# A change to a kernel

A Trainium2 kernel in Tile. Each change is traced through the code before it is run; then its result is given, and at the end why.

## The inputs

The reference program's inputs, by name, type and shape:

~~~text
x: float32 [16, 128, 256]
ctx_512: float32 [16, 128, 128]
itok_BxS2xS_0_7: int32 [16, 128, 128]
L0_attn_Wq: float32 [256, 256]
L0_attn_bq: float32 [256]
L0_attn_Wk: float32 [256, 256]
L0_attn_bk: float32 [256]
L0_attn_Wv: float32 [256, 256]
L0_attn_bv: float32 [256]
L0_attn_Wo: float32 [256, 256]
L0_attn_bo: float32 [256]
L0_xattn_proj_in: float32 [8, 512, 256]
L0_xattn_proj_out: float32 [8, 256, 512]
L0_ffn_weight: float32 [256, 256]
~~~

## The kernel

This version passes the check below.

~~~python
import math
from contextlib import ExitStack
import concourse.bass as bass
import concourse.tile as tile
from concourse import mybir
from concourse.bass import ts
from concourse.masks import make_identity
from concourse._compat import with_exitstack
F32 = mybir.dt.float32
BF16 = mybir.dt.bfloat16
I32 = mybir.dt.int32
AF = mybir.ActivationFunctionType
ALU = mybir.AluOpType
AX = mybir.AxisListType
P = 128
MASKED = -1e30
TAKEN = -3e38
MAGIC = 12582912.0
def view(ap, offset, dims):
    return bass.AP(ap.tensor, ap.offset + offset, [ap.ap[0], *dims])
@with_exitstack
def decoder_kernel(ctx: ExitStack, tc: tile.TileContext, i: dict, out: bass.AP):
    nc = tc.nc
    NB, S, D = 16, 128, 256
    NH, DH, TOPK = 16, 16, 32
    E, DFF = 8, 512
    SIZES = (1, 1, 2, 2, 2, 2, 2, 2, 2)
    SUBS = (1, 2, 2, 2, 2, 2, 2, 2, 2)
    HALF = S // 2
    FIRST = [sum(SIZES[:t]) for t in range(len(SIZES))]
    NT = len(SIZES)
    TB = max(SIZES)
    T = TB * S
    DC = D // P
    FIRST_UNITS = DC * SUBS[0]
    FC = DFF // P
    HC = NH // DC
    HG = HC // 2
    NQ = S // 32
    SCALE = 1.0 / (DH ** 0.5)
    const = ctx.enter_context(tc.tile_pool(name="const", bufs=1))
    wts = ctx.enter_context(tc.tile_pool(name="wts", bufs=1))
    b1 = ctx.enter_context(tc.tile_pool(name="b1", bufs=1))
    b2 = ctx.enter_context(tc.tile_pool(name="b2", bufs=2))
    b3 = ctx.enter_context(tc.tile_pool(name="b3", bufs=3))
    PS = bass.MemoryType.PSUM
    ps = ctx.enter_context(tc.tile_pool(name="ps", bufs=4, space=PS))
    psh = ctx.enter_context(tc.tile_pool(name="psh", bufs=2, space=PS))
    pso = ctx.enter_context(tc.tile_pool(name="pso", bufs=2, space=PS))
    ctx.enter_context(tc.manual_schedule(engines={e.engine for e in (nc.tensor, nc.vector, nc.scalar, nc.gpsimd)}))
    def psum(name, dtype=F32):
        return ps.tile([P, 512], dtype, tag="ps", name=name)
    def early(t, name, pool):
        if t > 3:
            return psum(name)
        if pool is psh:
            return pool.tile([P, 2, T], F32, tag="ph", name=name).rearrange("p w s -> p (w s)")
        return pool.tile([P, 512], F32, tag="po", name=name)
    def tokens(t):
        return slice(FIRST[t] * S, (FIRST[t] + SIZES[t]) * S)
    def load_T(t, q):
        xT = b3.tile([P, DC, T], F32, tag="xT", name=f"xT{t}")
        q.dma_start(xT[:, :, : SIZES[t] * S], i["xT"][:, tokens(t)].rearrange("(c p) s -> p c s", p=P))
        return xT
    def load_half(xT, t):
        src = i["xT"][:, : 2 * S].rearrange("(c p) (b h s) -> h c p b s", p=P, b=2, h=2)
        for c in range(DC):
            nc.sync.dma_start(view(xT[:, c], t * HALF, [[S, 2], [1, HALF]]), src[t, c])
    def load_x(t):
        x = b3.tile([P, TB, D], F32, tag="x", name=f"x{t}")
        if t < 2:
            for b in range(2):
                nc.sync.dma_start(x[ts(b, HALF), 0], i["x"][b * S + t * HALF : b * S + (t + 1) * HALF, :])
        else:
            nc.sync.dma_start(x[:, : SIZES[t]], i["x"][tokens(t), :].rearrange("(b p) d -> p b d", p=P))
        return x
    def load(t, q):
        return load_T(t, q), load_x(t)
    def load_gates(t):
        n, bs = SIZES[t], slice(FIRST[t], FIRST[t] + SIZES[t])
        w = b3.tile([P, TB, S], F32, tag="ctx", name=f"ctx{t}")
        k = b3.tile([P, TB, S], I32, tag="tok", name=f"tok{t}")
        for a, name in ((w, "ctx_512"), (k, "itok")):
            if t < 2:
                nc.sync.dma_start(
                    a[:, 0].rearrange("k (b s) -> k b s", b=2), i[name][:2, :, ts(t, HALF)].rearrange("b k s -> k b s")
                )
            else:
                nc.sync.dma_start(a[:, :n], i[name][bs].rearrange("b k s -> k b s"))
        return w, k
    def weight(name, loads):
        w = wts.tile([P, DC, D], F32, tag=name, name=name)
        src = i[name].rearrange("(c p) o -> p c o", p=P)
        for q, cols in loads:
            q.dma_start(w[:, :, cols], src[:, :, cols])
        return w
    wqT = weight("WqT", [(nc.scalar, ts(0, P))])
    xT0 = b3.tile([P, DC, T], F32, tag="xT", name="xT0")
    load_half(xT0, 0)
    wkT = weight("WkT", [(nc.sync, ts(0, P))])
    bq = const.tile([P, DC], F32, name="bq")
    bk = const.tile([P, DC], F32, name="bk")
    nc.scalar.dma_start(bq, i["bq"])
    nc.scalar.dma_start(bk, i["bk"])
    nc.scalar.preload_act_table_set("natural_log_exp_and_others")
    for w, name in ((wqT, "WqT"), (wkT, "WkT")):
        nc.sync.dma_start(w[:, :, ts(1, P)], i[name].rearrange("(c p) o -> p c o", p=P)[:, :, ts(1, P)])
    load_half(xT0, 1)
    loaded = xT0, load_x(0)
    wvT = weight("WvT", [(nc.sync, slice(0, D))])
    next_loaded = xT0, load_x(1)
    bo = const.tile([P, D], F32, name="bo")
    nc.sync.dma_start(bo, i["bo"].partition_broadcast(P))
    third_loaded = load(2, nc.sync)
    bv = const.tile([P, DC], F32, name="bv")
    with nc.allow_non_contiguous_dma(reason="one row"):
        nc.sync.dma_start(bv, i["bv"].rearrange("(c p) -> p c", p=P))
    woT = weight("WoT", [(nc.sync, slice(0, D))])
    wf = wts.tile([P, DC, D], F32, tag="Wf", name="Wf")
    nc.sync.dma_start(wf, i["Wf"].rearrange("(c p) o -> p c o", p=P))
    gates0 = load_gates(0)
    hada = wts.tile([P, P], F32, name="hada")
    w_in = wts.tile([P, E, DC, DFF], F32, name="w_in")
    w_out = wts.tile([P, E, FC, D], F32, name="w_out")
    def load_experts(es):
        for e in es:
            nc.sync.dma_start(w_in[:, e], i["w_in"][e].rearrange("(c p) d -> p c d", p=P))
            nc.sync.dma_start(w_out[:, e], i["w_out"][e].rearrange("(c p) d -> p c d", p=P))
    hm8 = const.tile([P, HC], F32, name="hm8")
    nc.gpsimd.memset(hm8, 1.0)
    for base, step in ((0, 1), (DH - 1, -1)):
        nc.gpsimd.affine_select(
            out=hm8, in_=hm8, compare_op=ALU.is_ge, fill=0.0, base=base, pattern=[[-DH * step, HC]],
            channel_multiplier=step,
        )
    hmask = const.tile([P, HG], F32, name="hmask")
    nc.gpsimd.tensor_tensor(hmask, hm8[:, :HG], hm8[:, HG:], ALU.add)
    cm4 = b2.tile([P, S], F32, tag="junk", name="cm4").rearrange("p (h k) -> p h k", h=HG)
    nc.gpsimd.memset(cm4, 0.0)
    nc.gpsimd.affine_select(
        out=cm4, in_=cm4, compare_op=ALU.is_ge, fill=MASKED, base=0, pattern=[[-32, HG], [-1, 32]], channel_multiplier=1
    )
    nc.gpsimd.affine_select(
        out=cm4, in_=cm4, compare_op=ALU.is_ge, fill=0.0, base=0, pattern=[[-32, HG], [0, 32]], channel_multiplier=1
    )
    cmask = const.tile([P, 32], F32, name="cmask")
    ident = const.tile([P, P], F32, name="ident")
    make_identity(nc, ident)
    ident16 = const.tile([P, P], BF16, name="ident16")
    nc.gpsimd.tensor_copy(ident16, ident)
    def buffers(shape, n, name):
        return [const.tile(shape, F32, name=f"{name}{k}") for k in range(n)]
    kTs = buffers([P, TB, 2, S], 5, "kT")
    pTs = buffers([P, HC, S], 2, "pT")
    vms = buffers([P, NH // 2, 3 * DH], 6, "vm")
    qblks = buffers([P, TB, NQ, HG, 32], 4, "qblk")
    def odd(vm):
        return vm[:, :, DH : 2 * DH]
    zero = const.tile([P, 1], F32, name="zero")
    nc.vector.memset(zero, 0.0)
    mask16 = b1.tile([P, TB, D], BF16, tag="qi", name="mask16").rearrange("p b d -> p (b d)")[:, : 3 * P]
    nc.vector.memset(mask16, 0.0)
    for z in (kTs[0][:, :, :, :HALF], kTs[1][:, :, :, :HALF]):
        nc.vector.memset(z, 0.0)
    nc.vector.tensor_reduce(cmask, cm4.rearrange("p h k -> p k h"), AX.X, ALU.add)
    for at, step in ((32, HALF), (2 * P, 32)):
        nc.gpsimd.tensor_copy(
            view(mask16, at, [[step, 4], [1, 32]]), cmask.unsqueeze(1).to_broadcast([P, 4, 32])
        )
    for z in (odd(vms[0]), odd(vms[1])):
        nc.vector.memset(z, 0.0)
    nc.vector.memset(pTs[0], 0.0)
    for z in (
        kTs[0][:, :, :, HALF:], qblks[0][:, 1], kTs[1][:, :, :, HALF:], qblks[1][:, 1],
        kTs[2], qblks[2], kTs[3], qblks[3], kTs[4],
    ):
        nc.gpsimd.memset(z, 0.0)
    def zeros_later(zs):
        for z in zs:
            nc.scalar.copy(z, zero.unsqueeze(2).to_broadcast(list(z.shape)))
    ROW = 640
    PLACE = {(0, 3): 0, (1, 3): 128, (0, 2): 256, (0, 0): 352, (1, 2): 384, (1, 0): 480, (0, 1): 512, (1, 1): 576}
    BLOCKS = [(0, 0), (1, 0), (0, 1), (1, 1), (0, 2), (1, 2), (0, 3), (1, 3)]
    WHOLE = [(PLACE[g, j], 32 * (j + 1)) for g, j in BLOCKS], 2, [(0, 352), (384, 256)], [(6, 2), (2, 2), (4, 2), (0, 2)]
    EARLY = [(2 * P + 32 * k, 32) for k in range(4)] + [(HALF * k, HALF) for k in range(4)], 4, [(0, 2 * P)], [(4, 4), (0, 4)]
    LATE = [(256, 96), (352, 96), (0, P), (P, P)], 0, [(0, 448)], [(2, 2), (0, 2)]
    NEWTON = 0.5 ** (1 / 3)
    eps = const.tile([P, 1], F32, name="eps")
    nc.vector.memset(eps, 1e-5)
    log_n = const.tile([P, 1], F32, name="log_n")
    nc.vector.memset(log_n, math.log(NEWTON))
    def root_begin(mv, n, name, eng):
        var = b2.tile([P, TB], F32, tag="var", name=f"var_{name}")[:, :n]
        eng.tensor_scalar(var, mv[:, :n, 1], 1e-5, None, ALU.add)
        rstd = b2.tile([P, TB], F32, tag="rstd", name=f"rstd_{name}")[:, :n]
        nc.scalar.activation(rstd, mv[:, :n, 1], AF.Ln, bias=eps)
        nc.scalar.activation(rstd, rstd, AF.Exp, scale=-0.5, bias=log_n)
        return var, rstd
    def root_end(var, rstd, n, eng):
        for b in range(n):
            r = rstd[:, b : b + 1]
            eng.tensor_scalar(var[:, b : b + 1], var[:, b : b + 1], r, r, ALU.mult, ALU.mult)
            eng.tensor_scalar(r, var[:, b : b + 1], 1.5 / NEWTON, r, ALU.subtract, ALU.mult)
    def norm(dst, src, name, eng=nc.gpsimd):
        n = src.shape[1]
        mv = b2.tile([P, TB, 2], F32, tag="mv", name=f"mv_{name}")
        for b in range(n):
            st = b2.tile([P, 6], F32, tag="st", name=f"st_{name}_{b}")
            nc.vector.bn_stats(st, src[:, b])
            nc.vector.bn_aggr(mv[:, b], st)
        var, rstd = root_begin(mv, n, name, eng)
        yield
        if name[0] == "e":
            yield
        root_end(var, rstd, n, eng)
        if eng is nc.gpsimd:
            yield
        for b in range(n):
            nc.vector.tensor_scalar(
                dst[:, b], src[:, b], mv[:, b, 0:1], rstd[:, b : b + 1], ALU.subtract, ALU.mult
            )
    def queries_keys(t, c, xT):
        n = SIZES[t]
        pps = [early(t, f"pqk{t}_{c}", psh).rearrange("p (w s) -> p w s", w=2)] * 2
        if (t, c) == (0, 0):
            pps = [pps[0], psum("pk").rearrange("p (w s) -> p w s", w=2)]
        for j, w in enumerate((wqT, wkT)):
            for cc in range(DC):
                nc.tensor.matmul(
                    pps[j][:, j, : n * S], w[:, cc, ts(c, P)],
                    view(xT[:, cc], t * HALF, [[S, 2], [1, HALF]]) if t < 2 else xT[:, cc], start=cc == 0, stop=cc == DC - 1
                )
        k = (max(t, 1) - 1) * DC + c
        kT, qblk = kTs[k % len(kTs)], qblks[k % len(qblks)]
        if t < 2:
            qblk = qblk.rearrange("p b m h q -> p (b m) h q")
        parts, n = (slice(t * HALF, (t + 1) * HALF), 2) if t < 2 else (slice(0, S), n)
        blocks = slice(NQ * t, NQ * (t + 1))
        m = 2 if t < 2 else NQ
        ins = None
        if (t, c) == (0, 0):
            for h in range(HG):
                nc.vector.tensor_scalar(
                    qblk[:, blocks, h], pps[0][:, 0, :S].rearrange("p (m q) -> p m q", q=32),
                    bq[:, c : c + 1], hmask[:, h : h + 1], ALU.add, ALU.mult,
                )
        else:
            qT = b2.tile([P, TB, S], F32, tag="qT", name=f"qT{t}_{c}").rearrange("p b s -> p (b s)")[:, : n * m * 32]
            ins = nc.scalar.activation(qT, pps[0][:, 0, : n * m * 32], AF.Identity, bias=bq[:, c : c + 1])
        for g in range(2):
            rows = ts(g, 64)
            ins = nc.scalar.activation(
                kT[rows, :n, g, parts], pps[1][rows, 1, : n * m * 32].rearrange("p (b s) -> p b s", b=n), AF.Identity,
                bias=bk[rows, c : c + 1],
            )
        if (t, c) == (0, 1):
            for h in range(HG):
                src = qT.rearrange("p (m q) -> p m q", q=32)
                if h % 2:
                    nc.scalar.activation(qblk[:, blocks, h], src, AF.Copy, scale=hmask[:, h : h + 1])
                else:
                    ins = nc.gpsimd.tensor_scalar(qblk[:, blocks, h], src, hmask[:, h : h + 1], None, ALU.mult)
        elif t == 1:
            for h in range(HC):
                ins = nc.sync.dma_start(
                    qblk[ts(h, DH), blocks, h % HG], qT[ts(h, DH)].rearrange("p (m q) -> p m q", q=32)
                )
        elif t > 1:
            for h in range(HC):
                ins = nc.sync.dma_start(
                    qblk[ts(h, DH), :n, :, h % HG].rearrange("p b m q -> p (b m) q"),
                    qT[ts(h, DH)].rearrange("p (b m q) -> p (b m) q", b=n, q=32),
                )
        return qblk, kT, ins
    def values(t, xT, x):
        for b in range(SIZES[t] if t else 2):
            pv = early(t, f"pv{t}_{b}", pso)
            for c in range(DC):
                nc.tensor.matmul(pv[:, :D], xT[:, c, ts(b, S)], wvT[:, c], start=c == 0, stop=c == DC - 1)
            ins = nc.scalar.copy(
                view(vms[(FIRST[t] + b) % len(vms)], 0, [[3 * DH, 8], [2 * DH, 2], [1, DH]]),
                pv[:, :D].rearrange("p (g h d) -> p g h d", g=8, h=2),
            )
    def residual(t):
        x = inputs[t][1]
        for b in range(SIZES[t]):
            nc.gpsimd.tensor_tensor(x[:, b], x[:, b], bo, ALU.add)
    def attn_scores(n, qblk, kT, b):
        t = units[n][0]
        def block(b, j):
            return (qblk[:, b, j] if t > 1 else qblk[:, NQ * t + 2 * b + j % 2]).rearrange("p h q -> p (h q)")
        if t == 0:
            part = psum(f"ps_{n}")
            nc.tensor.matmul(part[:, : 3 * P], ident16, mask16, start=True, stop=False)
            for b in range(2):
                for j, at, step in ((1, P * b, HALF), (0, 2 * P + HALF * b, 32)):
                    ins = nc.tensor.matmul(
                        view(part, at, [[step, 2], [1, 32 * (j + 1)]]), block(b, j),
                        kT[:, b, :, : 32 * (j + 1)], start=False, stop=b == 1 and j == 0,
                    )
            return part, ins
        sc = b2.tile([P, ROW], F32, tag="sc", name=f"sc{n}")
        if t == 1:
            part = psum(f"ps_{n}")
            for j, at, step in ((3, 0, P), (2, 256, 96)):
                ins = nc.tensor.matmul(
                    view(part, at, [[step, 2], [1, 32 * (j + 1)]]), block(b, j),
                    kT[:, b, :, : 32 * (j + 1)], start=True, stop=True,
                )
            nc.scalar.copy(sc[:, :448], part[:, :448])
            for at, step in ((96, P), (320, 96)):
                d = view(sc, at, [[step, 2], [1, 32]])
                nc.gpsimd.tensor_tensor(d, d, cmask.unsqueeze(1).to_broadcast([P, 2, 32]), ALU.add)
            return sc, ins
        parts = [psum(f"ps{k}_{n}") for k in range(2)]
        for j in (3, 2, 1, 0):
            at, step = PLACE[0, j] % 512, PLACE[1, j] - PLACE[0, j]
            ins = nc.tensor.matmul(
                view(parts[PLACE[0, j] // 512], at, [[step, 2], [1, 32 * (j + 1)]]),
                block(b, j), kT[:, b, :, : 32 * (j + 1)], start=True, stop=True,
            )
        for k, cols in enumerate((slice(0, 512), slice(512, ROW))):
            nc.scalar.copy(sc[:, cols], parts[k][:, : cols.stop - cols.start])
        for at, step, count, width in ((320, 128, 2, 2), (96, 128, 2, 1), (544, 64, 2, 1)):
            d = view(sc, at, [[step, count], [32, width], [1, 32]] if width > 1 else [[step, count], [1, 32]])
            m = cmask.unsqueeze(1).to_broadcast([P, count * width, 32])
            if width > 1:
                m = cmask.unsqueeze(1).unsqueeze(1).to_broadcast([P, count, width, 32])
            nc.gpsimd.tensor_tensor(d, d, m, ALU.add)
        return sc, ins
    weights, mids = {}, {}
    def attn_weights(n, sc):
        wk = b3.tile([P, ROW], F32, tag="wk", name=f"wk{n}")
        ex = b2.tile([P, ROW], F32, tag="ex", name=f"ex{n}")
        weights[n] = wk
        blocks, short, _, _ = kind = (EARLY, LATE, WHOLE)[min(units[n][0], 2)]
        count, half = len(blocks), len(blocks) // 2
        def keys(m):
            return slice(blocks[m][0], sum(blocks[m]))
        if kind is WHOLE:
            nc.gpsimd.memset(wk[:, keys(1)], 0.0)
        m8 = b2.tile([P, len(BLOCKS), TOPK], F32, tag="m8", name=f"m8{n}")[:, :count]
        nb = b2.tile([P, len(BLOCKS)], F32, tag="nb", name=f"nb{n}")[:, :count]
        z = b2.tile([P, len(BLOCKS)], F32, tag="z", name=f"z{n}")[:, :count]
        d8 = b2.tile([P, len(BLOCKS) - 2, TOPK], F32, tag="d8", name=f"d8{n}")[:, : count - short]
        def exponentials(ms):
            for m in ms:
                nc.scalar.activation(
                    ex[:, keys(m)], sc[:, keys(m)], AF.Exp, bias=nb[:, m : m + 1], scale=SCALE,
                    accum_out=z[:, m : m + 1] if m < short else None,
                )
        late = n == FIRST_UNITS
        for r in range(TOPK // 8):
            left = wk if r else sc
            for m in range(0 if r == 0 else short, count):
                nc.vector.max(m8[:, m, ts(r, 8)], left[:, keys(m)])
            if r == 0:
                nc.vector.tensor_scalar(nb, m8[:, :, 0], -SCALE, None, ALU.mult)
            if r == TOPK // 8 - 1:
                (nc.gpsimd if 3 < n <= LAST[2] else nc.vector).tensor_tensor(
                    d8, m8[:, short:], m8[:, short:, 0:1].to_broadcast([P, count - short, TOPK]), ALU.subtract
                )
                nc.scalar.activation(d8, d8, AF.Exp, scale=SCALE)
            yield
            if r == 1 + late:
                exponentials(range(half))
            if r == 2:
                exponentials(range(half, count))
            for m in range(short, count):
                nc.vector.match_replace(wk[:, keys(m)], m8[:, m, ts(r, 8)], left[:, keys(m)], TAKEN)
            yield
        unfinished[n] = wk, ex, z, d8, kind
        if n not in lag:
            attn_finish(n)
        yield
    unfinished = {}
    def attn_finish(n):
        wk, ex, z, d8, (blocks, short, spans, groups) = unfinished.pop(n)
        nc.vector.tensor_reduce(z[:, short:], d8, AX.X, ALU.add)
        rz = b2.tile([P, len(BLOCKS)], F32, tag="rz", name=f"rz{n}")[:, : len(blocks)]
        nc.vector.reciprocal(rz, z)
        for at, size in spans:
            cols = slice(at, at + size)
            nc.vector.scalar_tensor_tensor(wk[:, cols], wk[:, cols], TAKEN, ex[:, cols], ALU.is_equal, ALU.mult)
        for m, k in groups:
            (at, size), src = blocks[m], ex if m < short else wk
            dims = [[blocks[m + 1][0] - at, k], [1, size]]
            (nc.vector if n == 1 and m else nc.gpsimd).tensor_tensor(
                view(wk, at, dims), view(src, at, dims), rz[:, m : m + k].unsqueeze(2).to_broadcast([P, k, size]), ALU.mult
            )
    def attn_turn(n):
        p = weights.pop(n)
        big = psum(f"pta{n}")
        mid = mids[n] = psum(f"ptb{n}")
        t = units[n][0]
        pT = pTs[n % len(pTs)]
        if t == 0:
            for k in range(3):
                nc.tensor.transpose(big[:, ts(k, P)], p[:, ts(k, P)], ident)
            for g in range(2):
                nc.scalar.copy(
                    view(pT[:HALF, HG * g], 32, [[HALF, 2], [S, HG], [1, 32]]),
                    big[ts(g, HALF), : 2 * P].rearrange("p (b h q) -> p b h q", b=2, q=32),
                )
                for b in range(2):
                    nc.scalar.copy(
                        pT[:32, ts(g, HG), b * HALF : b * HALF + 32],
                        big[ts(2 * b + g, 32), 2 * P : 3 * P].rearrange("p (h q) -> p h q", q=32),
                    )
            return
        if t == 1:
            for k, (at, size) in enumerate(LATE[0]):
                nc.tensor.transpose(big[:size, ts(k, P)], p[:, at : at + size], ident)
            for rows, cols, q in ((96, slice(0, 256), HALF), (P, slice(256, 512), 96)):
                nc.scalar.copy(pT[:rows, :, q : q + 32], big[:rows, cols].rearrange("p (h q) -> p h q", q=32))
            return
        for k, at in enumerate((256, 384, 0, 128)):
            nc.tensor.transpose(big[:, ts(k, P)], p[:, at : at + P], ident)
        nc.tensor.transpose(mid[:, :P], p[:, 512 : 512 + P], ident)
        for rows, src, heads, q in (
            (96, big[0:96, 0:256], slice(0, 8), 64),
            (32, big[96:128, 0:256], slice(0, 8), 0),
            (128, big[:, 256:512], slice(0, 8), 96),
            (64, mid[0:64, :P], slice(0, 4), 32),
            (64, mid[64:128, :P], slice(4, 8), 32),
        ):
            nc.scalar.copy(pT[0:rows, heads, q : q + 32], src.rearrange("p (h q) -> p h q", q=32))
    def attn_apply(n, oT, c, b):
        pT, t = pTs[n % len(pTs)], units[n][0]
        av = mids.pop(n)[:, P : P + S]
        if t == 0:
            parts = [(k, ts(k, HALF), k * HALF) for k in range(2)]
        else:
            parts = [(b, slice(HALF, S), b * HALF) if t == 1 else (FIRST[t] + b, slice(0, S), b * S)]
        for k_b, (batch, qs, _) in enumerate(parts):
            vm = vms[batch % len(vms)]
            size = S if t > 1 else HALF
            for k in range(2):
                for g in range(4):
                    h = 2 * g + k
                    nc.tensor.matmul(
                        av[ts(g, 32), k_b * size : (k_b + 1) * size],
                        vm[:, c * HC // 2 + g, k * DH : (k + 2) * DH], pT[:, h, qs], start=k == 0, stop=k == 1,
                    )
        size = sum(S if t > 1 else HALF for _ in parts)
        to = parts[0][2]
        nc.scalar.activation(oT[:, c, to : to + size], av[:, :size], AF.Identity, bias=bv[:, c : c + 1])
    def attn_end(t, oT, x):
        n = SIZES[t]
        r = b1.tile([P, TB, D], F32, tag="r", name=f"r1_{t}")
        py = psum(f"py{t}").rearrange("p (b d) -> p b d", b=TB)
        for b in range(n):
            for c in range(DC):
                nc.tensor.matmul(py[:, b], oT[:, c, ts(b, S)], woT[:, c], start=c == 0, stop=c == DC - 1)
        yield
        nc.vector.scalar_tensor_tensor(r[:, :n], py[:, :n], -1.0, x[:, :n], ALU.mult, ALU.subtract)
        x1 = b2.tile([P, TB, D], F32, tag="x1", name=f"x1_{t}")
        yield from norm(x1[:, :n], r[:, :n], f"a{t}", nc.vector)
        yield
        todo.append((t, x1, transposed(t, x1)))
    def transposed(t, x1):
        n = SIZES[t]
        x1T = b2.tile([P, DC, T], F32, tag="x1T", name=f"x1T{t}")
        pt = psum(f"px1{t}").rearrange("p (c s) -> p c s", c=DC)
        for b in range(n):
            for c in range(DC):
                nc.tensor.transpose(pt[:, c, ts(b, S)], x1[:, b, ts(c, P)], ident)
        nc.scalar.copy(x1T[:, :, : n * S], pt[:, :, : n * S])
        return x1T
    gates = {}
    gating, summed = {}, {}
    def token_gates(t):
        summed[t] = -1
        n, (w, tok) = SIZES[t], gate_inputs.pop(t)
        wt = b1.tile([P, 2, TB, S], F32, tag="wt", name=f"wt{t}")
        tf = wt[:, 1]
        nc.gpsimd.tensor_copy(tf[:, :n], tok[:, :n])
        yield
        pg = psum(f"pg{t}").rearrange("p (a b s) -> p a b s", a=2, b=TB)
        for b in range(n):
            nc.tensor.transpose(pg[:, 0, b], w[:, b], ident)
            nc.tensor.transpose(pg[:, 1, b], tf[:, b], ident)
        nc.scalar.copy(wt[:, :, :n], pg[:, :, :n])
        gates[t] = gate = b2.tile([P, TB, E], F32, tag="gate", name=f"gate{t}")
        yield
        for e in range(E):
            for b in range(n):
                junk = b2.tile([P, S], F32, tag="junk", name=f"junk{t}_{b}_{e}")
                nc.vector.scalar_tensor_tensor(
                    junk, wt[:, 1, b], float(e), wt[:, 0, b], ALU.is_equal, ALU.mult,
                    accum_out=gate[:, b, e : e + 1],
                )
            summed[t] = e
            yield
    def experts(t, x1, x1T, acc):
        n = SIZES[t]
        up_cost, down_cost = 0.2 + 0.8 * n, 1.8
        def down(e, hT, bs=range(n)):
            while summed[t] < e:
                next(gating[t])
            part = None
            if t < NT - 1:
                part = b2.tile([P, TB, D], F32, tag="part", name=f"part{t}_{e}")
            for b in bs:
                po = pso.tile([P, 512], F32, tag="po", name=f"po{t}_{e}_{b}")[:, :D]
                for f in range(FC):
                    nc.tensor.matmul(
                        po, hT[:, f, ts(b, S)], w_out[:, e, f], start=f == 0, stop=f == FC - 1
                    )
                if t == NT - 1:
                    nc.vector.scalar_tensor_tensor(
                        acc[:, b], po, gates[t][:, b, e : e + 1], (acc if e else x1)[:, b], ALU.mult, ALU.add
                    )
                else:
                    nc.scalar.activation(part[:, b], po, AF.Copy, scale=gates[t][:, b, e : e + 1])
                yield down_cost
            if t < NT - 1:
                sums.append(lambda: nc.gpsimd.tensor_tensor(
                    acc[:, :n], (acc if e else x1)[:, :n], part[:, :n], ALU.add
                ))
        waiting, sums, ends, tiles = None, [], [], {}
        if t == NT - 1:
            hada_n = b2.tile([P, P], F32, tag="junk", name="hada_n")
            nc.sync.dma_start(hada_n, i["hada"][P:, P:])
        def last_steps(order):
            for k in order:
                next(ends[k], None)
        for e in range(E):
            hT = b2.tile([P, FC, T], F32, tag="hT", name=f"hT{t}_{e}")
            for k in range(FC // 2):
                ph = psh.tile([P, 2, T], F32, tag="ph", name=f"ph{t}_{e}_{k}")
                for f in range(2):
                    for c in range(DC):
                        nc.tensor.matmul(
                            ph[:, f, : n * S], w_in[:, e, c, ts(2 * k + f, P)], x1T[:, c, : n * S],
                            start=c == 0, stop=c == DC - 1,
                        )
                ins = nc.scalar.activation(hT[:, ts(k, 2), : n * S], ph[:, :, : n * S], AF.Relu)
                if k == 1 and sums:
                    sums.pop(0)()
                yield up_cost
            if t == NT - 1 and e == E - 1:
                for b in range(n):
                    for k, one in enumerate((waiting, (e, hT))):
                        yield from down(*one, [b])
                        last_steps([0] * b)
                    ends.append(last_ffn(t, b, acc, tiles, hada_n))
                    last_steps([b])
                last_steps((0, 1, 0, 1, 0, 1, 1, 0, 1, 1, 0, 1) if n == 2 else [0] * 7)
                return
            if waiting:
                yield from down(*waiting)
            waiting = (e, hT)
        yield from down(*waiting)
        for add in sums:
            add()
    def cost(n):
        return E * (2 * (0.2 + 0.8 * n) + 1.8 * n)
    wfT = wts.tile([P, DC, D], BF16, name="wfT")
    wfs = wts.tile([P, D], F32, name="wfs")
    def ternary():
        for c in range(DC):
            s = b2.tile([P, 1], F32, tag="ws", name=f"ws{c}")
            up = b1.tile([P, D], F32, tag="t1", name=f"wup{c}")
            nc.scalar.activation(up, wf[:, c], AF.Abs, accum_out=s)
            nc.gpsimd.tensor_scalar(s, s, 1.0 / D, 1e-5, ALU.mult, ALU.max)
            half = b2.tile([P, 2], F32, tag="wrs", name=f"wrs{c}")
            for k, f in enumerate((0.5, -0.5)):
                nc.gpsimd.tensor_scalar(half[:, k : k + 1], s, f, None, ALU.mult)
            nc.gpsimd.tensor_scalar(up, wf[:, c], half[:, 0:1], None, ALU.is_gt)
            lo = b1.tile([P, D], F32, tag="t2", name=f"wlo{c}")
            nc.gpsimd.tensor_scalar(lo, wf[:, c], half[:, 1:2], None, ALU.is_lt)
            tern = b2.tile([P, D], BF16, tag="tern", name=f"tern{c}")
            nc.gpsimd.tensor_tensor(tern, up, lo, ALU.subtract)
            yield
            yield
            pt = psum(f"pwf{c}", BF16)
            for k in range(DC):
                nc.tensor.transpose(pt[:, ts(k, P)], tern[:, ts(k, P)], ident16)
            nc.scalar.copy(wfT[:, :, ts(c, P)], pt[:, :D].rearrange("p (c s) -> p c s", c=DC))
            pw = psum(f"pws{c}")
            nc.tensor.matmul(pw[:, :P], s.to_broadcast([P, P]), ident, start=True, stop=True)
            nc.scalar.copy(wfs[:, ts(c, P)], pw[:, :P])
        yield
    FFN_STEPS = 19
    def tmp(name, tag, dtype=F32):
        return b1.tile([P, TB, D], dtype, tag=tag, name=name)
    def product(y, pf, s, x2, n, eng):
        for b in range(n):
            nc.vector.scalar_tensor_tensor(y[:, b], pf[:, b], s[:, b : b + 1], wfs, ALU.mult, ALU.mult)
        eng.tensor_tensor(x2, y, x2, ALU.add)
    def pairs(a, c, half):
        n = a.shape[1]
        return view(a, c * half, [[2 * half, n * D // (2 * half)], [1, half]])
    def ffn(t, acc):
        n = 2 if t == 1 else SIZES[t]
        x2 = tmp(f"x2_{t}", "x2")[:, :n]
        yield from norm(x2, acc[:, :n], f"e{t}", nc.vector if t < 3 else nc.gpsimd)
        yield
        xh = x2
        for k in range(8):
            from_, xh, half = xh, tmp(f"xh{t}_{k}", ("t1", "xh")[k % 2])[:, :n], P >> k
            for c, op in enumerate((ALU.add, ALU.subtract)):
                nc.gpsimd.tensor_tensor(pairs(xh, c, half), pairs(from_, 0, half), pairs(from_, 1, half), op)
            yield
        s = b2.tile([P, TB], F32, tag="qs", name=f"qs{t}")[:, :n]
        nc.vector.tensor_reduce(s, xh, AX.X, ALU.max, apply_absolute_value=True)
        nc.vector.tensor_scalar(s, s, 16 * 1e-5, 1.0 / 7.0, ALU.max, ALU.mult)
        rs = b2.tile([P, TB], F32, tag="qrs", name=f"qrs{t}")[:, :n]
        nc.vector.reciprocal(rs, s)
        nc.gpsimd.tensor_scalar(s, s, 1.0 / 16.0, None, ALU.mult)
        q = tmp(f"q{t}", "t1")[:, :n]
        for b in range(n):
            nc.vector.tensor_scalar(q[:, b], xh[:, b], rs[:, b : b + 1], MAGIC, ALU.mult, ALU.add)
        qi = tmp(f"qi{t}", "qi", BF16)[:, :n]
        nc.vector.tensor_scalar(qi, q, MAGIC, 7.0, ALU.subtract, ALU.min)
        yield
        pq = psum(f"pq{t}", BF16).rearrange("p (b d) -> p b d", b=TB)
        for b in range(n):
            for c in range(DC):
                nc.tensor.transpose(pq[:, b, ts(c, P)], qi[:, b, ts(c, P)], ident16)
        qT = tmp(f"qiT{t}", "qiT", BF16)[:, :n]
        nc.scalar.copy(qT, pq[:, :n])
        yield
        pf = psum(f"pf{t}").rearrange("p (b d) -> p b d", b=TB)
        for b in range(n):
            for c in range(DC):
                nc.tensor.matmul(pf[:, b], qT[:, b, ts(c, P)], wfT[:, c], start=c == 0, stop=c == DC - 1)
        yield
        y = tmp(f"y{t}", "t2")[:, :n]
        product(y, pf, s, x2, n, nc.gpsimd)
        yield
        yield from norm(y, x2, f"f{t}")
        if t == 1:
            for b in range(2):
                nc.sync.dma_start(out[ts(b, S), :].rearrange("(h p) d -> p h d", h=2), y[ts(b, HALF)])
        else:
            nc.sync.dma_start(out[tokens(t), :].rearrange("(b p) d -> p b d", p=P), y)
        yield
    def last_ffn(t, b, acc, tiles, hada_n):
        tag = f"{t}_{b}"
        def part(name, tag, dtype=F32):
            if name not in tiles:
                tiles[name] = tmp(f"{name}{t}", tag, dtype)
            return tiles[name][:, b]
        def norm_begin(src, name):
            mv = b2.tile([P, TB, 2], F32, tag="mv", name=f"mv_{name}{tag}")
            st = b2.tile([P, 6], F32, tag="st", name=f"st_{name}{tag}")
            nc.vector.bn_stats(st, src)
            nc.vector.bn_aggr(mv[:, 0], st)
            return mv[:, 0], root_begin(mv, 1, f"{name}{tag}", nc.vector)
        mv, (var, w) = norm_begin(acc[:, b], "e")
        xm = part("xm", "t1")
        nc.vector.tensor_scalar(xm, acc[:, b], mv[:, 0:1], None, ALU.subtract)
        yield
        pt = psum(f"psd{tag}")
        for c in range(DC):
            nc.tensor.transpose(pt[:, ts(c, P)], xm[:, ts(c, P)], ident)
        xmT = part("xmT", "xh")
        nc.scalar.copy(xmT, pt[:, :D])
        root_end(var, w, 1, nc.vector)
        least = b2.tile([P, 1], F32, tag="least", name=f"least{tag}")
        nc.gpsimd.tensor_scalar(least, mv[:, 1:2], 1e-5, w, ALU.add, ALU.mult)
        nc.gpsimd.tensor_scalar(least, least, -1e-5 / 7.0, None, ALU.mult)
        x2 = part("x2", "x2")
        nc.gpsimd.tensor_scalar(x2, xm, w, None, ALU.mult)
        yield
        px = psum(f"pxh{tag}")
        for k in range(DC):
            for c in range(DC):
                nc.tensor.matmul(
                    px[:, ts(k, P)], xmT[:, ts(c, P)], hada_n if k * c else hada, start=c == 0, stop=c == DC - 1
                )
        yield
        s = b2.tile([P, TB], F32, tag="qs", name=f"qs{tag}")[:, :1]
        nc.vector.tensor_reduce(s, px[:, :D], AX.X, ALU.max, apply_absolute_value=True)
        nc.vector.tensor_scalar(s, s, 1.0 / 7.0, least, ALU.mult, ALU.max)
        rs = b2.tile([P, TB], F32, tag="qrs", name=f"qrs{tag}")[:, :1]
        nc.vector.reciprocal(rs, s)
        q = part("q", "t2")
        nc.vector.tensor_scalar(q, px[:, :D], rs, MAGIC, ALU.mult, ALU.add)
        qi = part("qi", "qi", BF16)
        nc.vector.tensor_scalar(qi, q, MAGIC, 7.0, ALU.subtract, ALU.min)
        nc.gpsimd.tensor_tensor(s, s, w, ALU.mult)
        yield
        pq = psum(f"pq{tag}", BF16)
        for c in range(DC):
            nc.tensor.transpose(pq[:, ts(c, P)], qi[:, ts(c, P)], ident16)
        qT = part("qiT", "qiT", BF16)
        nc.scalar.copy(qT, pq[:, :D])
        yield
        pf = psum(f"pf{tag}")
        for c in range(DC):
            nc.tensor.matmul(pf[:, :D], qT[:, ts(c, P)], wfT[:, c], start=c == 0, stop=c == DC - 1)
        yield
        y = part("y", "r")
        nc.vector.scalar_tensor_tensor(y, pf[:, :D], s, wfs, ALU.mult, ALU.mult)
        nc.vector.tensor_tensor(x2, y, x2, ALU.add)
        mv, (var, w) = norm_begin(x2, "f")
        yield
        root_end(var, w, 1, nc.vector)
        nc.vector.tensor_scalar(y, x2, mv[:, 0:1], w, ALU.subtract, ALU.mult)
        toks = slice((FIRST[t] + b) * S, (FIRST[t] + b + 1) * S)
        nc.sync.dma_start(out[toks, :], y)
        yield
    units = [(t, c, b) for t in range(NT) for c in range(DC) for b in range(SUBS[t])]
    inputs, qk, outs, scores = {0: loaded, 1: next_loaded, 2: third_loaded}, {}, {}, {}
    gate_inputs = {0: gates0}
    todo = []
    projected = []
    def project(u):
        if u >= len(units) or units[u][:2] in projected:
            return
        t, c, _ = units[u]
        projected.append((t, c))
        *qk[t, c], ins = queries_keys(t, c, inputs[t][0])
        if c == 0 and 2 < t < NT - 1:
            inputs[t + 1] = load(t + 1, nc.sync)
        if t == 2:
            with tc.issue_after(ins.ins):
                load_experts(range(3) if c == 0 else range(3, E))
                if c:
                    nc.sync.dma_start(hada, i["hada"][0:P, 0:P])
        if (t, c) == (1, DC - 1):
            gate_inputs[1] = load_gates(1)
    def carry(t):
        if t < NT:
            values(t, *inputs[t])
            for k in (0, 1) if t == 0 else (t,):
                residual(k)
    def score(u):
        if u < len(units):
            t, c, b = units[u]
            scores[u], ins = attn_scores(u, *qk[t, c], b)
            return ins
    STEPS = 2 * (TOPK // 8) + 1
    LAG = 1
    LAST = [DC * sum(SUBS[: t + 1]) - 1 for t in range(NT)]
    plan = {}
    lag = {u: LAG for u in range(len(units)) if u > FIRST_UNITS and u not in LAST}
    def at(step, fn, *args):
        plan.setdefault(step, []).append(lambda: fn(*args))
    def open_tile(t):
        outs[t] = b2.tile([P, DC, T], F32, tag="oT", name=f"oT{t}")
    def products(u):
        t, c, b = units[u]
        attn_apply(u, outs[t], c, b)
    ending = {}
    def end(t):
        if t not in ending:
            ending[t] = attn_end(t, outs[t], inputs[t][1])
        next(ending[t], None)
    def next_of_gates(t):
        if t not in gating:
            gating[t] = token_gates(t)
        next(gating[t], None)
    def next_gates(t):
        if t < NT:
            gate_inputs[t] = load_gates(t)
    for u, (t, c, b) in enumerate(units):
        s, quick = STEPS * (u + 1), u < FIRST_UNITS
        if (c, b) == (0, 0):
            at(s - STEPS, open_tile, t)
        if u in lag:
            at(s + lag[u], attn_finish, u)
        late = lag.get(u, 0)
        turn = s + (0 if quick else late + 2 if u in lag else 1)
        at(turn, attn_turn, u)
        at(turn + 2, products, u)
        if u == LAST[t]:
            for k in (2, 3, 4, 4) if quick else (4, 6, 8, 9):
                at(s + k, end, t)
            for k in (-3, -1, *range(5, 5 + E)) if quick else (-5, -3, *range(9, 9 + E)):
                at(s + k, next_of_gates, t)
            at(s - 1, next_gates, t + 2)
    for u in range(len(units) - 1):
        at(STEPS * u + (5 if u == FIRST_UNITS else 1), score, u + 1)
    for step, u in ((3, 2), (5, 4), (7, 6), (STEPS + 3, 8)):
        at(step, project, u)
    for step, t in ((7, 2),):
        at(step, carry, t)
    for u in range(FIRST_UNITS + 1, len(units)):
        at(STEPS * u + 5, project, u + 6)
        if u + 6 < len(units) and units[u + 6][1:] == (0, 0):
            at(STEPS * u + 7, carry, units[u + 6][0])
    for step, zs in ((1, [odd(vms[2]), odd(vms[3])]), (6, [pTs[1], odd(vms[4]), odd(vms[5])])):
        at(step, zeros_later, zs)
    weights_of_last = ternary()
    for step in (38, 40, 47, 49, 56):
        at(step, next, weights_of_last)
    begin = [STEPS * (LAST[t] + 1) + (10 if t else 5) for t in range(NT)]
    def attention():
        project(0)
        score(0)
        project(1)
        carry(0)
        inputs[3] = load(3, nc.sync)
        for u in range(len(units)):
            yield from attn_weights(u, scores.pop(u))
        for _ in range(begin[-1] - STEPS * len(units)):
            yield
    def rest():
        ready = None
        for t in range(NT):
            while not todo:
                yield None
            _, x1, x1T = todo.pop(0)
            if t != 1:
                both = b2.tile([P, TB, D], F32, tag="acc", name=f"acc{t}")
            acc = both[:, t : t + 1] if t < 2 else both
            slots, taken, first = E * (2 + SIZES[t]), 0, 5 if t < 4 else 3
            for k, c in enumerate(experts(t, x1, x1T, acc)):
                if ready and (k - first) * FFN_STEPS >= taken * (slots - 1 - first):
                    taken += 1
                    next(ready, None)
                yield c
            for _ in ready or ():
                pass
            ready = ffn(t, both) if 0 < t < NT - 1 else None
    def pace(step):
        got = 0.0
        for t in range(NT - 1):
            part = min(max(step - begin[t], 0), begin[t + 1] - begin[t])
            got += cost(SIZES[t]) * part / (begin[t + 1] - begin[t])
        return got
    work = rest()
    done = 0.0
    for step, _ in enumerate(attention()):
        for fn in plan.get(step, ()):
            fn()
        while done < pace(step):
            c = next(work)
            if c is None:
                break
            done += c
    for _ in work:
        pass
def kernel(**inputs):
    import numpy as np
    import concourse.bacc as bacc
    from concourse.bass_utils import run_bass_kernel_spmd
    a = {k: np.asarray(v) for k, v in inputs.items()}
    D, P_ = 256, 128
    x = a["x"].reshape(-1, D)
    h = np.array([[1.0]])
    while h.shape[0] < D:
        h = np.block([[h, h], [h, -h]])
    laid = {
        "x": x,
        "xT": x.T,
        "ctx_512": a["ctx_512"],
        "itok": a["itok_BxS2xS_0_7"],
        "WqT": a["L0_attn_Wq"].T,
        "WkT": a["L0_attn_Wk"].T,
        "WvT": a["L0_attn_Wv"].T,
        "WoT": a["L0_attn_Wo"].T,
        "bq": a["L0_attn_bq"].reshape(2, P_).T,
        "bk": a["L0_attn_bk"].reshape(2, P_).T,
        "bv": a["L0_attn_bv"],
        "bo": a["L0_attn_bo"],
        "w_in": a["L0_xattn_proj_in"].transpose(0, 2, 1),
        "w_out": a["L0_xattn_proj_out"].transpose(0, 2, 1),
        "Wf": a["L0_ffn_weight"],
        "hada": (h / np.sqrt(D)).astype(np.float32),
    }
    nc = bacc.Bacc("TRN2", target_bir_lowering=False, num_devices=1)
    arrays, args = {}, {}
    for name, v in laid.items():
        v = np.ascontiguousarray(v)
        arrays[f"in_{name}"] = v
        args[name] = nc.dram_tensor(f"in_{name}", v.shape, mybir.dt.from_np(v.dtype), kind="ExternalInput").ap()
    out = nc.dram_tensor("out_y", x.shape, F32, kind="ExternalOutput").ap()
    with tile.TileContext(nc) as tc:
        decoder_kernel(tc, args, out)
    r = run_bass_kernel_spmd(nc, [arrays], core_ids=[0])
    return r.results[0]["out_y"].reshape(a["x"].shape)
~~~

## The check

Each version is built for the chip and then run in the instruction-level simulator with its race detector on. The run must end, and the outputs must be finite and agree with the reference within bounds. A version can fail by a data race, a semaphore race, a deadlock, NaN or inf, wrong values, a read of memory that it has not written, or a refusal by the build. The simulator fills memory that was never written with NaN and refuses most reads of bytes that still belong to an earlier tile. Tile gives a tile its slot at its first write; tiles of one tag take their slots in the order in which the code first writes them, while other ready work may be reordered; a deadlock over slots is found when the kernel is built. The race detector takes semaphore waits and drains, with what follows from them, as order. Queue order serves between TensorE's matmuls and transposes, except in the row-tile case below; on another engine it does not order a compute instruction's write after an earlier compute instruction's read, whatever the distance. It also counts as data races, when nothing orders them, two engines on one PSUM bank and 32-partition quadrant, reads included; two matmuls from different row tiles of one tiling mode into one bank and quadrant; and two Pool instructions in which different Q7 cores both read or both write the same 16 partitions, the cores being counted from each operand's start partition. A wait on an engine's compute instruction covers its earlier compute instructions. Most reads of SBUF or PSUM bytes last written under another tensor's name are refused, padding included.

## Change 1, to the kernel above

~~~diff
--- before.py
+++ after.py
@@ -253,10 +253,10 @@
                 kT[rows, :n, g, parts], pps[1][rows, 1, : n * m * 32].rearrange("p (b s) -> p b s", b=n), AF.Identity,
                 bias=bk[rows, c : c + 1],
             )
-        if (t, c) == (0, 1):
+        if (t, c) in ((0, 1), (1, 0)):
             for h in range(HG):
                 src = qT.rearrange("p (m q) -> p m q", q=32)
-                if h % 2:
+                if h % 2 and t == 0:
                     nc.scalar.activation(qblk[:, blocks, h], src, AF.Copy, scale=hmask[:, h : h + 1])
                 else:
                     ins = nc.gpsimd.tensor_scalar(qblk[:, blocks, h], src, hmask[:, h : h + 1], None, ALU.mult)
@@ -357,7 +357,7 @@
             if r == 0:
                 nc.vector.tensor_scalar(nb, m8[:, :, 0], -SCALE, None, ALU.mult)
             if r == TOPK // 8 - 1:
-                (nc.gpsimd if 3 < n <= LAST[2] else nc.vector).tensor_tensor(
+                nc.vector.tensor_tensor(
                     d8, m8[:, short:], m8[:, short:, 0:1].to_broadcast([P, count - short, TOPK]), ALU.subtract
                 )
                 nc.scalar.activation(d8, d8, AF.Exp, scale=SCALE)
@@ -716,10 +716,10 @@
         *qk[t, c], ins = queries_keys(t, c, inputs[t][0])
         if c == 0 and 2 < t < NT - 1:
             inputs[t + 1] = load(t + 1, nc.sync)
-        if t == 2:
+        if (t, c) in ((1, 1), (2, 0)):
             with tc.issue_after(ins.ins):
-                load_experts(range(3) if c == 0 else range(3, E))
-                if c:
+                load_experts(range(3) if t == 1 else range(3, E))
+                if t == 2:
                     nc.sync.dma_start(hada, i["hada"][0:P, 0:P])
         if (t, c) == (1, DC - 1):
             gate_inputs[1] = load_gates(1)
@@ -737,7 +737,7 @@
     LAG = 1
     LAST = [DC * sum(SUBS[: t + 1]) - 1 for t in range(NT)]
     plan = {}
-    lag = {u: LAG for u in range(len(units)) if u > FIRST_UNITS and u not in LAST}
+    lag = {u: LAG for u in range(len(units)) if u not in (LAST[0], *LAST[1:])}
     def at(step, fn, *args):
         plan.setdefault(step, []).append(lambda: fn(*args))
     def open_tile(t):
@@ -764,7 +764,7 @@
         if u in lag:
             at(s + lag[u], attn_finish, u)
         late = lag.get(u, 0)
-        turn = s + (0 if quick else late + 2 if u in lag else 1)
+        turn = s + (late + 2 if u in lag else 0 if quick else 1)
         at(turn, attn_turn, u)
         at(turn + 2, products, u)
         if u == LAST[t]:
@@ -775,9 +775,9 @@
             at(s - 1, next_gates, t + 2)
     for u in range(len(units) - 1):
         at(STEPS * u + (5 if u == FIRST_UNITS else 1), score, u + 1)
-    for step, u in ((3, 2), (5, 4), (7, 6), (STEPS + 3, 8)):
+    for step, u in ((3, 2), (STEPS + 3, 4), (2 * STEPS + 3, 6), (3 * STEPS + 3, 8)):
         at(step, project, u)
-    for step, t in ((7, 2),):
+    for step, t in ((2 * STEPS + 5, 2),):
         at(step, carry, t)
     for u in range(FIRST_UNITS + 1, len(units)):
         at(STEPS * u + 5, project, u + 6)
@@ -786,7 +786,7 @@
     for step, zs in ((1, [odd(vms[2]), odd(vms[3])]), (6, [pTs[1], odd(vms[4]), odd(vms[5])])):
         at(step, zeros_later, zs)
     weights_of_last = ternary()
-    for step in (38, 40, 47, 49, 56):
+    for step in (60, 62, 69, 71, 78):
         at(step, next, weights_of_last)
     begin = [STEPS * (LAST[t] + 1) + (10 if t else 5) for t in range(NT)]
     def attention():
~~~

### Trace

1. The hunks, in order.
 - `queries_keys`: (1,0) joins the masked-copy branch. All four heads go to GpSimd, writing `qblks[0]` blocks 4..7 from `qT`, where eight sync DMAs did so before.
 - `attn_weights`: the `d8` subtraction moves from GpSimd to VectorE for n = 4..9.
 - `project`: expert loads 0..2 hang on (1,1). Loads 3..7 and `hada` hang on (2,0).
 - `lag`: every unit not in `LAST`, so units 0 and 2 join.
 - `turn`: a lagged quick unit uses late + 2.
 - Projections of units 4, 6, 8 move to steps 12, 21, 30, and `carry(2)` to step 23.
 - `ternary` moves to steps 60, 62, 69, 71, 78.

2. Numbers. SUBS gives units 0..1 to tile 0, 2..5 to tile 1 and 6..9 to tile 2. `FIRST_UNITS` = 2·1 = 2, LAST = 1, 5, 9, ..., and STEPS = 9. `attn_weights` yields 4·2 + 1 = 9 times, so unit u occupies steps 9u..9u+8.

3. Does the masked copy give the same `qblk`? For t = 1, `n, m` = 2, 2, so `qT` has 128 columns, viewed as 4 blocks of 32. `blocks = slice(NQ * t, NQ * (t + 1))` is 4..7, and `qblk` was viewed as `p (b m) h q` with 8 blocks. `hmask` is `hm8[:, :HG]` plus `hm8[:, HG:]`, which is 1 where (p // 16) % 4 == h. The DMAs wrote rows of head h to slot `h % HG` and left zeros elsewhere, so the values agree. The bias is already in `qT` through `AF.Identity, bias=bq`.

4. Is the new operation legal and ordered? All its operands are SBUF fp32 on 128 partitions from partition 0, and the pointer scalar is `[P, 1]`. No PSUM operand is involved, which the Trainium skill's GPSIMD page would forbid. The earlier `qblks[0][:, 1]` memset is also a Pool instruction over the same bytes, and core k writes the same 16 partitions in both. The bytes stay in one tile name, so Tile tracks the write after write. `h % 2 and t == 0` keeps the ScalarE path for (0,1) only.

5. `ins` feeds `issue_after`. For (1,1), c = 1 is outside the tuple, so the `elif t == 1` branch sets `ins` to a sync DMA. For (2,0), `t > 1` does the same. Both are on the engine of `load_experts`. In (1,0) `ins` is a Pool instruction, but nothing hangs on it.

6. Are all weights traced before a read? Loads 0..2 are traced at step 12, and loads 3..7 with `hada` at step 21. `begin[0]` is 9·2 + 5 = 23 and `pace(23)` is 0, so the first expert matmul is traced at step 24 or later. `hada` is read only in `last_ffn`. Every read finds its writer.

7. Unit 0 with lag. `unfinished[0]` is set before the yield of step 8. `attn_finish` runs at 9 + 1 = 10, `attn_turn` at 12 and `products` at 14. Unit 1 is in `LAST`, so it finishes inside its own generator before step 17's yield, turns at 18 and multiplies at 20. `end(0)` at 20, 21, 22, 22 comes after `products(1)`, which is appended first at step 20. `oT0` is therefore complete when `py0` reads it.

8. Unit 2: finish 28, turn 30, products 32. Unit 3: finish 37, turn 39, products 41. `pTs[0]` is read by unit 0 at 14 before unit 2 rewrites it at 30. `pTs[1]` is zeroed at 6, turned at 18, read at 20 and rewritten at 39.

9. Do longer lives run out of slots?
 - `wk` has 3: `wk0` ends at 12, `wk3` starts after step 27; `wk2` ends at 30, `wk5` starts after 45.
 - `ex` has 2: `ex0` ends at 10 and `ex2` is first written after step 22. `ex2` ends at 28 and `ex4` starts after 38.
 - `z0` and `d8` of unit 0 end at 10, before unit 2 writes its own; those of unit 2 end at 28, before unit 4 begins after step 35.
 - `rz` is allocated inside `attn_finish`, in order.

 None of these tags needs a slot whose last reader is coded later.

10. PSUM tag `ps`, 4 slots. `ps_0` serves unit 0 directly as `sc` until the exponentials after step 4, and `attn_finish` never reads `sc`. `ps_1` lives from step 1 until after 13. At step 10 `ps_2` is copied out at once. At 12 `pta0` joins `ps_1`, and `ptb0` is first written at 14, so at most 3 are live. `pg0` at 17 is evacuated at once. At 28..32 `ps_4`, `pta2` and `ptb2` are short-lived. Projections up to tile 3 use `psh`, except the keys of (0,0), which use `ps`, and `values` uses `pso`. Their evacuations follow the matmuls in code, also at steps 21, 23 and 30, the last beside the experts.

11. Are the late projections in time? `score(4)` at 28 needs (1,1) from step 12. `score(6)` at 46 needs (2,0) from 21, and `score(8)` at 64 needs (2,1) from 30. `project(9)` at 32 finds (2,1) done, and `project(10)` for (3,0) follows at 41. The order of tiles is kept. `qblks[0]` is rewritten at 41 after `score(3)` at 23.

12. Inputs. `xT4` at step 41 needs the slot of `xT0`, last read by project (1,1) at 12. `x3` waits for `x0`, read at step 21 by `end(0)`. Could that block the `qblk` DMAs on sync? `manual_schedule` names only TensorE, VectorE, ScalarE and GpSimd, so ready sync DMAs may be placed ahead of it. The two blocks of `issue_after` wait only on `qblk` DMAs, whose `qT` needs no `x3`. That leaves no cycle. Gates 1 load at 12, gates 2 at 17, and `token_gates(1)` first reads at 49.

13. `carry(2)` at 23 writes `vms[2]` and `vms[3]`, whose middle columns are zeroed at step 1. Their first reader is `products(6)`, well after step 60. `x2` gets `bo` at 23, before `end(2)`.

14. `ternary` needs five `next` calls, and the last at 78 writes the second halves of `wfT` and `wfs`. `ffn(1)` starts only alongside `experts(2)`, paced from `begin[2]` = 100. Tags `t1` and `t2` have one slot; the weights' temporaries end before `ffn` begins.

15. `d8` on VectorE reads only SBUF `m8`. Its result goes to ScalarE and then to `tensor_reduce`, in both cases through tracked tiles. The Trainium skill's VectorE page warns that the drain does not protect a same-engine read after write; Tile emits the wait for `m8` by its dependence.

16. Weighing: no fault found. The riskiest new access is the Pool write of `qblks[0]` blocks 4..7, closed by the `hmask` pattern and by `score(2)` being coded at step 10. Next is the lag of unit 0, closed by `turn` = 12 before unit 1's at 18. What remains is the builder's placing of sync DMAs around `x3`. The version is expected to pass.

Verdict before the run: it passes the check (chance of passing: 88 in 100).

### Result

The version passed the check.

## Why change 1 passed

A near version produced NaN or inf:

~~~text
NonfiniteError: pta0_326 has 4096 nan elements, 100%
~~~

From that version to this one:

~~~diff
--- before.py
+++ after.py
@@ -765,5 +765,5 @@
             at(s + lag[u], attn_finish, u)
         late = lag.get(u, 0)
-        turn = s + (0 if quick else late + 2 if u in lag else 1)
+        turn = s + (late + 2 if u in lag else 0 if quick else 1)
         at(turn, attn_turn, u)
         at(turn + 2, products, u)
~~~

The easiest place to break was unit 0. The new `lag` admits it, so `attn_finish` runs at 9 + 1 = 10 instead of inside the generator. For `EARLY`, `short` is 4: `match_replace` fills only columns 0 to 255 of `wk`. Columns 256 to 383 get their first write in `attn_finish`, where group `(0, 4)` multiplies `ex` by `rz` into `wk`.

`turn = s + (late + 2 if u in lag else 0 if quick else 1)` puts `attn_turn` at 12, after that write. Unit 1 is not in `lag`, so it is finished before its turn at 18.

The near version tested `quick` first. Unit 0 turned at 9, before the finish at 10, and `nc.tensor.transpose(big[:, ts(k, P)], p[:, ts(k, P)], ident)` at k = 2 read unwritten columns. The 4096 NaN of `pta0` fit, likely, the first `nc.scalar.copy` of `big[ts(2 * b + g, 32), 2 * P : 3 * P]`: 32 partitions by 128 columns, all NaN.

The deciding rule comes from the code and the check: a dependence follows the order in which the code writes and reads, and unwritten memory is NaN. The kernel before the change was safe because unit 0 was outside `lag` and finished before its turn at 9.

On a chip. No chip run of this version is shown, and a pass in the simulator leaves that open.

The trace in hindsight. Step 7 decided it: finish 10, turn 12, products 14 for unit 0, all recounted and right. It did not say what the order protects, namely that columns 256 to 383 of `wk` are first written in `attn_finish`.

Step 16 gives a false closing reason for the lag: "closed by `turn` = 12 before unit 1's at 18". The true closing fact is finish at 10 before turn at 12; the near version's turn at 9 also preceded 18 and still gave NaN.

Step 12 rests on a guess about where the builder places sync DMAs around `x3`. The pass settles that doubt for this build, and that the moved projections and lagged units find their slots.

To carry over. When a finishing step is postponed for more units, recompute for each the step of its first reader, including special-cased early units, and check which columns only the finishing step writes.
